# Decoder layer: self-attention, cross-attention and a routed mixture of experts

A Trainium2 kernel in raw Bass, and a series of changes to it. Each change is traced through the code, then its result is given.

The kernel runs one decoder layer over eight 128-row tiles: local self-attention, cross-attention with folded weights, and shared and routed experts in two chunks of four tiles. Each engine has its own hand-ordered stream of small steps, and semaphores, counted per tile, fold unit or expert, are what orders one engine against another. TensorE transposes and multiplies into PSUM banks, ScalarE copies and exponentiates out of them, VectorE does maxima, residuals and routing, and Pool builds constants, normalises and splits weights. The bank `T1` is shared by several users (transposed tiles, logits, router weights, combine rows), and `T1_TURNS` lists the order in which they take it after the last `copy_qkT`, each TensorE write waiting for the ScalarE read of the turn before.

## The inputs

The reference program's inputs, by name, type and shape:

~~~text
x: float32 [4, 256, 128]
ctx_1024: float32 [4, 64, 128]
L0_attn_w_qkv: float32 [128, 384]
L0_attn_ln_w: float32 [128]
L0_attn_w_proj: float32 [128, 128]
L0_xattn_ln_gamma: float32 [128]
L0_xattn_ln_beta: float32 [128]
L0_xattn_w_q: float32 [128, 1024]
L0_xattn_w_kv: float32 [128, 2048]
L0_xattn_w_out: float32 [1024, 128]
L0_xattn_b_out: float32 [128]
L0_xattn_gate: float32 [1]
L0_ffn_router_w: float32 [16, 128]
L0_ffn_bias: float32 [16]
L0_ffn_gate_w: float32 [16, 128, 128]
L0_ffn_up_w: float32 [16, 128, 128]
L0_ffn_down_w: float32 [16, 128, 128]
L0_ffn_sh_gate_w: float32 [128, 256]
L0_ffn_sh_up_w: float32 [128, 256]
L0_ffn_sh_down_w: float32 [256, 128]
~~~

## The kernel

This version passes the check below. Parts that the changes do not touch are left out, as marked.

~~~python
from contextlib import ExitStack
import concourse.bass as bass
from concourse import mybir
F32 = mybir.dt.float32
F32R = mybir.dt.float32r
ALU = mybir.AluOpType
ACT = mybir.ActivationFunctionType
AX = mybir.AxisListType
P = 128
QUAD = 32
def decoder_layer(
    nc: bass.Bass,
    x_in: bass.AP,
    ctx_in: bass.AP,
    w_qkv: bass.AP,
    ln_w: bass.AP,
    w_proj: bass.AP,
    gamma: bass.AP,
    beta: bass.AP,
    w_q: bass.AP,
    w_kv: bass.AP,
    w_out: bass.AP,
# ... lines 23 to 33 left out
):
    B, T, D = x_in.shape
    NT = B * T // P
    TPB = T // P
    LS = 32
    HD = 8
    H1 = D // HD
    NR = 4
    NG = P // LS
    HR = H1 // NR
    VA = HR * (HD + 1)
    CTX = ctx_in.shape[1]
    INNER = w_q.shape[1]
    DH = 64
    H2 = INNER // DH
    NPAIR = H2 // 2
    E, _, F = gate_w.shape
    NSH = sh_gate_w.shape[1] // F
    NE = E + NSH
    NGRP = 4
    EPG = E // NGRP
    TOPK = 4
    CHUNK = 512
    NCH = B * T // CHUNK
    TPC = CHUNK // P
    SPREAD = 4
    LOADS = 4
    LN_EPS = 1e-5
    RMS_EPS = 1e-6
    NEG = -3.0e38
    assert D == P and F == P and CTX == 64 and HR == 4 and NR * QUAD == P and LS == QUAD
    with ExitStack() as ctx:
        def sb(name, shape, dt=F32):
            return ctx.enter_context(nc.sbuf_tensor(name, shape, dt))
        def sem(name):
            return ctx.enter_context(nc.semaphore(name))
        bank = [ctx.enter_context(nc.psum_tensor(f"bank{i}", [P, 512], F32)) for i in range(4, 8)]
        wide = ctx.enter_context(nc.psum_tensor("wide", [P, 4, 512], F32))
# ... lines 72 to 157 left out
        w_rows = nc.dram_tensor("w_rows", (NCH, P // 2, P), F32, kind="Internal").ap()
# ... lines 159 to 178 left out
        stored = sem("stored")
        zeroed = sem("zeroed")
        vbd_zero = sem("vbd_zeroed")
        k2_zero = sem("k2_zeroed")
# ... lines 183 to 185 left out
        nm_s = [sem(f"nmean{i}") for i in range(3)]
        ident_r = sem("ident_ready")
        const_r = sem("const_ready")
        headsel_r = sem("headsel_ready")
# ... lines 190 to 207 left out
        qkTp_s = sem("qk_transposed")
        qkT_s = sem("qkT_copied")
        kbd_s = sem("kbd_built")
        S1_s = sem("scores1")
# ... lines 212 to 225 left out
        f_copied = sem("fold_copied")
        xn2T_s = sem("xn2T_copied")
        S2_s = sem("scores2")
        mx2_s = sem("max2")
# ... lines 230 to 239 left out
        wsplit_lo = sem("w_lo")
        x3T_s = sem("x3T_copied")
        x3hi_s = sem("x3hi")
        x3lo_s = sem("x3lo")
        rwT_p = sem("rw_transposed")
        rwT_s = sem("rwT_copied")
        lg_s = sem("logits")
        eneg_s = sem("exp_logits")
        route = sem("route_step")
        comb_s = sem("combine_ready")
# ... lines 250 to 253 left out
        y_s = sem("down_done")
        awp_s = sem("weighted_by_pool")
        awv_s = sem("weighted_by_vector")
        rowsT_s = sem("weight_rows_transposed")
        rows_s = sem("weight_rows_copied")
        yc_s = sem("y_copied")
        yt_s = sem("y_turned")
        fin_s = sem("summed")
        T1, QK, FOLD, PV = bank[4], bank[5], bank[6], bank[7]
        VCOL, QKTCOL = P, 2 * P
        OUT2 = bank[5]
        PT2 = [bank[6], bank[7]]
        NK = NE * NCH
        ONE_PAIR = 4
        BY_VECTOR = ()
        def routed(k):
            return NE * (k // NE) + NSH <= k
        def weighted(k):
            same = [n for n in range(k + 1) if routed(n) and (n in BY_VECTOR) == (k in BY_VECTOR)]
            return (awv_s if k in BY_VECTOR else awp_s), len(same)
        def loads_before(k):
            return sum(routed(n) for n in range(k))
        def up_bank(k):
            return 2 if k < ONE_PAIR else 2 * ((k - ONE_PAIR) % 2)
        def bank_user(k):
            same = [n for n in range(k) if up_bank(n) == up_bank(k)]
            return same[-1] if same else None
        def gu_of(n):
            return gu_shared[:, n, :, :] if n < NSH else gu_routed[:, n - NSH, :, :]
        def dn_of(n):
            return dn_shared[:, n, :] if n < NSH else dn_routed[(n - NSH) * 2 // E][:, (n - NSH) % (E // 2), :]
        T1_TURNS = [("rw", 0), ("xn2", 0), ("xn2", 1), ("xn2", 2), ("xn2", 3), ("xn2", 4), ("x3", 0),
                    ("logits", 0), ("xn2", 5), ("x3", 1), ("logits", 1), ("xn2", 6), ("x3", 2), ("logits", 2),
                    ("xn2", 7), ("x3", 3), ("logits", 3), ("x3", 4), ("logits", 4), ("x3", 5), ("logits", 5),
                    ("x3", 6), ("logits", 6), ("x3", 7), ("logits", 7), ("rows", 0), ("rows", 1)]
        def t1_read(turn):
            kind, t = turn
            return {"xn2": xn2T_s, "x3": x3T_s, "logits": eneg_s, "rw": rwT_s, "rows": rows_s}[kind], t + 1
        def t1_free(kind, t):
            n = T1_TURNS.index((kind, t))
            return t1_read(T1_TURNS[n - 1]) if n else (qkT_s, NT)
        def scores_bank(t):
            return 2 * (t % 2) if t < TPC else 0
        UNITS = [("ctx", 0), ("wq", 0), ("wq", 1)] + [(kind, j) for j in range(NPAIR - 1) for kind in ("kv", "A")] + \
            [("kv", NPAIR - 1), ("A", NPAIR - 1)] + [("VW", j) for j in range(NPAIR)]
        unit_no = {u: n for n, u in enumerate(UNITS)}
        def fold_bank(u):
            return QK if u[0] == "VW" and u[1] % 2 == 1 else FOLD
        block = ctx.enter_context(nc.Block())
        @block.sync
        def _(sp):
            xt = x_in.rearrange("b (n p) d -> (b n) p d", p=P)
            ot = out.rearrange("b (n p) d -> (b n) p d", p=P)
            def load_x(a, b):
                sp.dma_start(x[:, a:b, :], xt[a:b].rearrange("n p d -> p n d")).then_inc(x_in_s[a], 16)
            def load_spread(k):
                c, e = k // NE, k % NE - NSH
                r = loads_before(k)
                if e == 0:
                    sp.wait_ge(rows_st, 16 * (c + 1))
                if r < SPREAD:
                    sp.wait_ge(f_copied, unit_no[("kv", NPAIR - 1)] + 1)
                else:
                    used = [n for n in range(k) if routed(n)][r - SPREAD]
                    sp.wait_ge(*weighted(used))
                sp.dma_start(spread[:, r % SPREAD, :, :],
                             w_rows[c].rearrange("(t e) q -> e t q", e=E)[e].partition_broadcast(P)
                             ).then_inc(sp_l[r % SPREAD], 16)
            def store_rows(c):
                sp.wait_ge(rows_s, c + 1)
                sp.dma_start(w_rows[c], w_rows_sb[0:TPC * E, c, :]).then_inc(rows_st, 16)
            def store_out(c):
                sp.wait_ge(fin_s, c + 1)
                sp.dma_start(ot[TPC * c:TPC * (c + 1)].rearrange("n p d -> p n d"),
                             x[:, TPC * c:TPC * (c + 1), :]).then_inc(stored, 16)
# ... lines 329 to 369 left out
        def _(pool):
# ... lines 371 to 378 left out
            def norm_p2(t):
                pool.wait_ge(rs2_s, t + 1)
                pool.tensor_tensor(p2[:, t % 3, :, :], p2[:, t % 3, :, :],
                                   rs2[:, t % 2, :].unsqueeze(2).to_broadcast([P, H2, CTX]), ALU.mult).then_inc(pn2_s, 1)
            def norm_apply(n, t):
                pool.wait_ge(rstd_s[n], t + 1)
                if t >= 2:
                    pool.wait_ge(xT_s[n], t - 1)
                pool.wait_ge(nm_s[n], t + 1)
                pool.tensor_scalar(xn[:, n, t % 2, :], x[:, t, :], nmean[:, n, t, :], rstd[:, n, t, :],
                                   ALU.add, ALU.mult).then_inc(xn_s[n], 1)
            pool.memset(half[:, :], -0.5).then_inc(zeroed, 1)
            pool.memset(ident[:, :], 0.0).then_inc(zeroed, 1)
            pool.memset(causal[:, :], 0.0).then_inc(zeroed, 1)
            pool.memset(headsel[:, :], 1.0).then_inc(zeroed, 1)
            pool.memset(lower[:, :, :], 1.0).then_inc(zeroed, 1)
            pool.memset(keep[:, :, :], 1.0).then_inc(zeroed, 1)
            pool.memset(zero_col[:, :], 0.0).then_inc(zeroed, 1)
            pool.memset(qmask[:, :], 0.0).then_inc(zeroed, 1)
            pool.wait_ge(zeroed, 8)
            pool.affine_select(out=ident[:, :], in_=ident[:, :], compare_op=ALU.not_equal, fill=1.0, base=0,
                               pattern=[[-1, P]], channel_multiplier=1).then_inc(ident_r, 1)
            norm_scale(0, 0, 1.0, LN_EPS)
            norm_scale(0, 1, 1.0, LN_EPS)
# ... lines 403 to 424 left out
            def build_kbd(t):
                pool.wait_ge(qkT_s, t + 1)
                if t == 0:
                    pool.wait_ge(hm_r, 2)
# ... lines 429 to 435 left out
            def late_constants():
                pool.affine_select(out=lower[:, :, :], in_=lower[:, :, :], compare_op=ALU.is_gt, fill=0.0, base=0,
                                   pattern=[[1, NGRP], [-1, NGRP]], channel_multiplier=0).then_inc(late_r, 1)
                pool.memset(keep[:, :, 0:1], 0.0).then_inc(late_r, 1)
                pool.memset(ones_row[:, :], 1.0).then_inc(bo_r, 1)
            def rms(t):
                pool.wait_ge(ss_s, 2 * (t + 1))
                pool.tensor_scalar(ms[:, t, :], ss[:, t, :], 1.0 / D, RMS_EPS, ALU.mult, ALU.add).then_inc(ms_s, 1)
                pool.wait_ge(ms_s, t + 1)
                pool.tensor_tensor(rqk[:, t, :], ms[:, t, :], half[:, :], ALU.pow).then_inc(rqk_s, 1)
            def zero_v2(j):
                pool.memset(v2[:, j, :, :, :], 0.0).then_inc(v2_zero, 1)
            def scale_bias():
                pool.wait_ge(tg_r, 1)
                pool.wait_ge(row_l, 16)
                pool.tensor_scalar(bias_out[:, :], row[:, :], tgate[0:1, :], None, ALU.mult).then_inc(bo_r, 1)
            def split_hi(n):
                pool.wait_ge(gu_l[0 if n < NSH else 1 + (n - NSH) * LOADS // E], 32)
                pool.tensor_tensor(gu_hi[:, n, :, :], gu_of(n),
                                   zero_col[:, :].unsqueeze(2).to_broadcast([P, 2, F]), ALU.add).then_inc(wsplit_hi, 1)
            def split_lo(n):
                pool.wait_ge(wsplit_hi, n + 1)
                pool.tensor_tensor(gu_lo[:, n, :, :], gu_of(n), gu_hi[:, n, :, :].bitcast(F32),
                                   ALU.subtract).then_inc(wsplit_lo, 1)
# ... lines 460 to 604 left out
        def _(sc):
            def gate_tanh():
                sc.wait_ge(rowb_r, 32)
                sc.activation(tgate[:, :], rowb[:, D + E:D + E + 1], ACT.Tanh).then_inc(tg_r, 1)
            def copy_xnT(t):
                sc.wait_ge(xT_s[0], t + 1)
                if t >= 2:
                    sc.wait_ge(v_s, t - 1)
                sc.copy(xnT[:, t % 2, :], T1[:, 0:P]).then_inc(xnT_s, 1)
            def squares(t):
                sc.wait_ge(qk_s, t + 1)
                for n in range(2):
                    if t >= 1:
                        sc.wait_ge(ss_s, 2 * t)
                    sc.activation(sq[:, n, :], QK[:, n * D:(n + 1) * D], ACT.Square,
                                  accum_out=ss[:, t, n:n + 1]).then_inc(ss_s, 1)
            def scale_qk(t):
                sc.wait_ge(rqk_s, t + 1)
                if t >= 2:
                    sc.wait_ge(qkTp_s, t - 1)
                for n in range(2):
                    sc.activation(qkn[:, t % 2, n, :], QK[:, n * D:(n + 1) * D], ACT.Copy,
                                  scale=rqk[:, t, n:n + 1]).then_inc(qkn_s, 1)
            def copy_qkT(t):
# ... lines 629 to 634 left out
                sc.activation(qkT[:, t % 2, :, :].rearrange("p n q -> p (n q)"), T1[:, QKTCOL:QKTCOL + 2 * P], ACT.Copy,
                              scale=lnw_col[:, :]).then_inc(qkT_s, 1)
            def exp1(t):
                sc.wait_ge(sub1_s, t + 1)
                if t >= 2:
                    sc.wait_ge(p1T_s, t - 1)
                sc.activation(p1[:, t % 2, :], s1[:, t % 2, :, :].rearrange("p h k -> p (h k)"),
                              ACT.Exp).then_inc(p1_s, 1)
            def copy_p1T(t):
                sc.wait_ge(p1T_s, t + 1)
                if t >= 1:
                    sc.wait_ge(y1_s, t)
                sc.copy(p1T[:, :, :].rearrange("p r q -> p (r q)"), PV[:, :]).then_inc(p1Tc_s, 1)
            def copy_yT(t):
                sc.wait_ge(yTp_s, t + 1)
                if t >= 1:
                    sc.wait_ge(o1_s, t)
                sc.copy(yT[:, :], PV[:, 2 * P:3 * P]).then_inc(yT_s, 1)
            def copy_fold(u):
                kind, j = u
                n = unit_no[u]
                sc.wait_ge(f_ready, n + 1)
                if kind == "ctx":
                    sc.copy(ctxT[:, :, :].rearrange("p b s -> p (b s)"), FOLD[:, 0:B * CTX]).then_inc(f_copied, 1)
                elif kind == "wq":
                    sc.activation(wqT[:, 4 * j:4 * j + 4, :].rearrange("p j d -> p (j d)"), FOLD[:, :], ACT.Copy,
                                  scale=float(DH) ** -0.5).then_inc(f_copied, 1)
                elif kind == "kv":
                    sc.wait_ge(v2_zero, j + 1)
                    for m, dst in enumerate((k2, v2)):
                        for h in range(2):
                            hs = slice(DH * h, DH * (h + 1))
                            last = sc.copy(dst[hs, j % 2 if m == 0 else j, :, h, :],
                                           FOLD[hs, m * B * CTX:(m + 1) * B * CTX].rearrange("p (b s) -> p b s", b=B))
                    last.then_inc(f_copied, 1)
                elif kind == "A":
                    sc.copy(qk_fold[:, :, j, :], FOLD[:, :].rearrange("p (b s) -> p b s", b=B)).then_inc(f_copied, 1)
                else:
                    sc.activation(vo_fold[:, j, :, :].rearrange("p b d -> p (b d)"), fold_bank(u), ACT.Copy,
                                  scale=tgate[:, :]).then_inc(f_copied, 1)
            def copy_xn2T(t):
                sc.wait_ge(xT_s[1], t + 1)
                if t == 0:
                    sc.wait_ge(small_l, 48)
                if t >= 2:
                    sc.wait_ge(S2_s, t - 1)
                sc.activation(xn2T[:, t % 2, :], T1[:, 0:P], ACT.Identity, scale=gamma_col[:, :],
                              bias=beta_col[:, :]).then_inc(xn2T_s, 1)
            def exp2(t):
                sc.wait_ge(sub2_s, t + 1)
                if t >= 3:
                    sc.wait_ge(p2T_s, 2 * (t - 2))
                sc.activation(p2[:, t % 3, :, :].rearrange("p h k -> p (h k)"),
                              s2[:, :, :].rearrange("p h k -> p (h k)"), ACT.Exp).then_inc(p2_s, 1)
            def copy_p2T(t, n):
                sc.wait_ge(p2T_s, 2 * t + n + 1)
                if t >= 1:
                    sc.wait_ge(o2_s, t)
                sc.copy(p2T[:, 4 * n:4 * n + 4, :].rearrange("p j q -> p (j q)"),
                        PT2[n if t < TPC else 1]).then_inc(p2Tc_s, 1)
            def copy_x3T(t):
                sc.wait_ge(xT_s[2], t + 1)
                if t >= 2:
                    sc.wait_ge(x3lo_s, t - 1)
                    sc.wait_ge(lg_s, t - 1)
                sc.copy(x3T[:, t % 2, :], T1[:, P:2 * P]).then_inc(x3T_s, 1)
                sc.wait_ge(x3T_s, t + 1)
                sc.copy(x3hi[:, t * P:(t + 1) * P], x3T[:, t % 2, :]).then_inc(x3hi_s, 1)
            def exp_logits(t):
                sc.wait_ge(lg_s, t + 1)
                sc.activation(eneg[:, t, :], T1[:, 2 * P:2 * P + E], ACT.Exp, scale=-1.0).then_inc(eneg_s, 1)
            def copy_rwT():
                sc.wait_ge(rwT_p, 1)
                sc.copy(rwT[:, :], T1[:, 3 * P:3 * P + E]).then_inc(rwT_s, 1)
            def copy_rows(c):
                sc.wait_ge(rowsT_s, c + 1)
                sc.copy(w_rows_sb[0:TPC * E, c, :], T1[0:TPC * E, 3 * P:4 * P]).then_inc(rows_s, 1)
            def silu(k):
                sc.wait_ge(h_s, k + 1)
                if k >= 2:
                    sc.wait_ge(g_s, k - 1)
                sc.activation(sil[:, k % 2, :], bank[up_bank(k)], ACT.Silu).then_inc(sil_s, 1)
            def copy_y(c):
                sc.wait_ge(y_s, NE * (c + 1))
                if c == 1:
                    sc.wait_ge(yt_s, 1)
                sc.copy(y_sb[:, :], (FOLD, PV)[c]).then_inc(yc_s, 1)
# ... lines 722 to 788 left out
            copy_fold(("A", 6))
            exp1(6)
            copy_fold(("kv", 7))
            copy_p1T(6)
            copy_rwT()
            copy_xn2T(0)
            copy_fold(("A", 7))
            copy_yT(6)
            exp1(7)
            copy_fold(("VW", 0))
            copy_xn2T(1)
            copy_p1T(7)
            copy_fold(("VW", 1))
            copy_yT(7)
            copy_fold(("VW", 2))
            exp2(0)
            copy_fold(("VW", 3))
            copy_xn2T(2)
            copy_fold(("VW", 4))
            copy_fold(("VW", 5))
            exp2(1)
            copy_fold(("VW", 6))
            copy_fold(("VW", 7))
            copy_xn2T(3)
            copy_p2T(0, 0)
            copy_p2T(0, 1)
            copy_xn2T(4)
            exp2(2)
            copy_p2T(1, 0)
            copy_p2T(1, 1)
            copy_x3T(0)
            exp_logits(0)
            copy_xn2T(5)
            exp2(3)
            copy_p2T(2, 0)
            copy_p2T(2, 1)
            copy_x3T(1)
            exp_logits(1)
            copy_xn2T(6)
            exp2(4)
            copy_p2T(3, 0)
            copy_p2T(3, 1)
            copy_x3T(2)
            exp_logits(2)
            copy_xn2T(7)
            exp2(5)
            copy_p2T(4, 0)
            copy_p2T(4, 1)
            copy_x3T(3)
            exp_logits(3)
            exp2(6)
            copy_p2T(5, 0)
            copy_p2T(5, 1)
            copy_x3T(4)
            exp_logits(4)
            exp2(7)
            copy_p2T(6, 0)
            copy_p2T(6, 1)
            copy_x3T(5)
            exp_logits(5)
            copy_p2T(7, 0)
            copy_p2T(7, 1)
            copy_x3T(6)
            exp_logits(6)
            copy_x3T(7)
            exp_logits(7)
            copy_rows(0)
            silu(0)
            silu(1)
            silu(2)
            silu(3)
            silu(4)
            silu(5)
            silu(6)
            silu(7)
            copy_rows(1)
# ... lines 865 to 895 left out
        def _(dve):
            def norm_stats(n, t):
                if n > 0:
                    dve.wait_ge((res1_s, res2_s)[n - 1], t + 1)
                else:
                    dve.wait_ge(x_in_s[(0, 1, 2, 2, 4, 4, 4, 4)[t]], 16)
                dve.bn_stats(stats[:, n, t % 2, :], x[:, t, :]).then_inc(bn_s[n], 1)
                dve.wait_ge(bn_s[n], t + 1)
                dve.bn_aggr(mv[:, n, t, :], stats[:, n, t % 2, :]).then_inc(mv_s[n], 1)
            def norm_apply(n, t):
                dve.wait_ge(rstd_s[n], min(t + 1, 4))
                if t >= 2:
                    dve.wait_ge(xT_s[n], t - 1)
                dve.tensor_scalar(xn[:, n, t % 2, :], x[:, t, :], mv[:, n, t, 0:1], rstd[:, n, t, :],
                                  ALU.subtract, ALU.mult).then_inc(xn_s[n], 1)
# ... lines 911 to 933 left out
            def max1_sub(t):
                s = s1[:, t % 2, :, :]
                dve.wait_ge(sm1_s, t + 1)
                dve.tensor_reduce(mx1[:, t % 2, :], s, AX.X, ALU.max).then_inc(mx1_s, 1)
                dve.wait_ge(mx1_s, t + 1)
                dve.tensor_tensor(s, s, mx1[:, t % 2, :].unsqueeze(2).to_broadcast([P, H1, LS]),
                                  ALU.subtract).then_inc(sub1_s, 1)
# ... lines 941 to 951 left out
            def residual1(t):
                dve.wait_ge(o1_s, t + 1)
                dve.tensor_tensor(x[:, t, :], PV[:, 3 * P:4 * P], x[:, t, :], ALU.add).then_inc(res1_s, 1)
# ... lines 955 to 964 left out
                                  ALU.subtract).then_inc(sub2_s, 1)
            def softmax2_sum(t):
                dve.wait_ge(p2_s, t + 1)
                dve.tensor_reduce(sum2[:, t % 2, :], p2[:, t % 3, :, :], AX.X, ALU.add).then_inc(sum2_s, 1)
                dve.wait_ge(sum2_s, t + 1)
                if t >= 2:
                    dve.wait_ge(pn2_s, t - 1)
                dve.reciprocal(rs2[:, t % 2, :], sum2[:, t % 2, :]).then_inc(rs2_s, 1)
            def residual2(t):
                dve.wait_ge(o2_s, t + 1)
                dve.wait_ge(xn_s[1], t + 1)
                dve.tensor_tensor(x[:, t, :], OUT2[:, 0:D], x[:, t, :], ALU.add).then_inc(res2_s, 1)
            def split_x3(t):
                dve.wait_ge(x3hi_s, t + 1)
                dve.tensor_tensor(x3lo[:, t * P:(t + 1) * P], x3T[:, t % 2, :],
                                  x3hi[:, t * P:(t + 1) * P].bitcast(F32), ALU.subtract).then_inc(x3lo_s, 1)
            step = [0]
            def then(ins):
                step[0] += 1
                ins.then_inc(route, 1)
            def all_before():
                dve.wait_ge(route, step[0])
            def views(ts):
                return (r_g[:, n, ts, :] for n in range(6))
            by_group = "p t (g a) -> p t g a"
            def tiles(c):
                return slice(c * TPC, (c + 1) * TPC), [P, TPC, E], [P, TPC, NGRP, NGRP]
            def biased_scores(c):
                ts, ev, gg = tiles(c)
                dve.wait_ge(eneg_s, ts.stop)
                dve.wait_ge(rowb_r, 32)
                dve.wait_ge(zeroed, 8)
                if step[0]:
                    all_before()
                then(dve.tensor_scalar(r_a[:, ts, :], eneg[:, ts, :], 1.0, None, ALU.add))
                all_before()
                then(dve.reciprocal(score[:, ts, :], r_a[:, ts, :]))
                all_before()
                then(dve.tensor_tensor(biased[:, ts, :], score[:, ts, :],
                                       rowb[:, D:D + E].unsqueeze(1).to_broadcast(ev), ALU.add))
            def group_scores(c):
                ts, ev, gg = tiles(c)
                gmax, cross, lmax, gs, rank, gpen = views(ts)
                pairs = biased[:, ts, :].rearrange("p t (g a b) -> p (t g) a b", g=NGRP, a=2)
                all_before()
                then(dve.tensor_tensor(r_p[:, ts, :, :].rearrange("p t g a -> p (t g) a"),
                                       pairs[:, :, :, 0], pairs[:, :, :, 1], ALU.add))
                then(dve.tensor_tensor(r_q[:, ts, :, :].rearrange("p t g a -> p (t g) a"),
                                       pairs[:, :, :, 0], pairs[:, :, :, 1], ALU.max))
                all_before()
                then(dve.tensor_tensor(gmax, r_p[:, ts, :, 0], r_p[:, ts, :, 1], ALU.max))
                then(dve.tensor_tensor(cross, r_q[:, ts, :, 0], r_q[:, ts, :, 1], ALU.add))
                all_before()
                then(dve.tensor_tensor(gs, gmax, cross, ALU.max))
            def rank_groups(c):
                ts, ev, gg = tiles(c)
                gmax, cross, lmax, gs, rank, gpen = views(ts)
                other = gs.unsqueeze(2).to_broadcast(gg)
                own = gs.unsqueeze(3).to_broadcast(gg)
                all_before()
                if c == 0:
                    dve.wait_ge(late_r, 2)
                then(dve.tensor_tensor(cmp_b[:, ts, :, :], other, own, ALU.is_gt))
# ... lines 1028 to 1085 left out
            def zero_vbd():
                dve.memset(vbd[:, :, :, :, :, :], 0.0).then_inc(vbd_zero, 1)
                dve.wait_ge(vbd_zero, 1)
                for h in range(HR):
                    dve.memset(vbd[QUAD * h:QUAD * (h + 1), :, :, :, h, HD:HD + 1], 1.0).then_inc(vbd_zero, 1)
            def head_mask():
                dve.wait_ge(headsel_r, 2)
                dve.tensor_reduce(hmask[:, :], headsel[:, :].rearrange("p (r h) -> p h r", r=NR), AX.X,
                                  ALU.add).then_inc(hm_r, 1)
                dve.wait_ge(hm_r, 1)
                dve.tensor_scalar(hmask[:, :], hmask[:, :], float(HD) ** -0.5, None, ALU.mult).then_inc(hm_r, 1)
            def zero_k2():
                for h in range(2):
                    dve.memset(k2[DH * h:DH * (h + 1), :, :, 1 - h, :], 0.0).then_inc(k2_zero, 1)
            def multiply(k):
                dve.wait_ge(sil_s, k + 1)
                dve.wait_ge(u_s, k + 1)
                if k >= 4:
                    dve.wait_ge(y_s, k - 3)
                dve.tensor_tensor(act[k % 4], sil[:, k % 2, :], bank[up_bank(k) + 1], ALU.mult).then_inc(g_s, 1)
# ... lines 1106 to 1113 left out
            def add_y(c):
                dve.wait_ge(yt_s, c + 1)
                xs = x[:, c * TPC:(c + 1) * TPC, :].rearrange("p t d -> p (t d)")
                dve.tensor_tensor(xs, QK, xs, ALU.add).then_inc(fin_s, 1)
# ... lines 1118 to 1254 left out
            multiply(16)
            multiply(17)
            multiply(18)
            multiply(19)
            multiply(20)
            multiply(21)
            multiply(22)
            multiply(23)
            add_y(0)
            multiply(24)
            multiply(25)
            multiply(26)
            multiply(27)
            multiply(28)
            multiply(29)
            multiply(30)
            multiply(31)
            multiply(32)
            multiply(33)
            multiply(34)
            multiply(35)
            add_y(1)
        @block.tensor
        def _(pe):
            def keep_busy(times):
                for _ in range(times):
                    pe.transpose(PV[:, 0:P], ident[:, :], ident[:, :])
            def transpose_xn(n, t, dst):
                pe.wait_ge(xn_s[n], t + 1)
                if n == 0 and t >= 1:
                    pe.wait_ge(qkT_s, t)
                if n >= 1:
                    pe.wait_ge(*t1_free(("xn2", "x3")[n - 1], t))
                pe.transpose(dst, xn[:, n, t % 2, :], ident[:, :]).then_inc(xT_s[n], 1)
            def project_qkv(t):
                pe.wait_ge(xnT_s, t + 1)
                if t == 0:
                    pe.wait_ge(wqkv_l, 16)
                if t >= 1:
                    pe.wait_ge(qkn_s, 2 * t)
                pe.matmul(QK[:, 0:2 * D], xnT[:, t % 2, :], wqkv_sb[:, 0:2 * D],
                          start=True, stop=True).then_inc(qk_s, 1)
            def project_v(t):
                wv = wqkv_sb[:, 2 * D:3 * D].rearrange("p (r h d) -> p r h d", r=NR, h=HR)
                for g in range(NG):
                    for h in range(HR):
                        last = pe.matmul(T1[QUAD * h:QUAD * (h + 1), VCOL + QUAD * g:VCOL + QUAD * (g + 1)],
                                         xnT[:, t % 2, LS * g:LS * (g + 1)], wv[:, :, h, :], start=True, stop=True)
                last.then_inc(v_s, 1)
            def transpose_qk(t):
                pe.wait_ge(qkn_s, 2 * (t + 1))
                pe.wait_ge(vbd_s, t + 1)
                for n in range(2):
                    last = pe.transpose(T1[:, QKTCOL + n * P:QKTCOL + (n + 1) * P], qkn[:, t % 2, n, :], ident[:, :])
                last.then_inc(qkTp_s, 1)
            def scores1(t):
                pe.wait_ge(qkT_s, t + 1)
                pe.wait_ge(kbd_s, t + 1)
                if t >= 1:
                    pe.wait_ge(sm1_s, t)
                for g in range(NG):
                    for r in range(NR):
                        rows = slice(QUAD * r, QUAD * (r + 1))
                        last = pe.matmul(wide[QUAD * g:QUAD * (g + 1), r, 0:P],
                                         qkT[rows, t % 2, 0, LS * g:LS * (g + 1)],
                                         kbd[rows, t % 2, g, :, :].rearrange("p h k -> p (h k)"), start=True, stop=True)
                last.then_inc(S1_s, 1)
            def transpose_p1(t):
                pe.wait_ge(p1_s, t + 1)
                if t >= 1:
                    pe.wait_ge(res1_s, t)
                for r in range(NR):
                    last = pe.transpose(PV[:, r * P:(r + 1) * P], p1[:, t % 2, r * P:(r + 1) * P], ident[:, :])
                last.then_inc(p1T_s, 1)
# ... lines 1329 to 1337 left out
            def project_y(t):
                pe.wait_ge(yn_s, t + 1)
                pe.transpose(PV[:, 2 * P:3 * P], yn[:, :, :].rearrange("p h d -> p (h d)"),
                             ident[:, :]).then_inc(yTp_s, 1)
            def project_out(t):
                if t == 0:
                    pe.wait_ge(wproj_l, 16)
                pe.wait_ge(yT_s, t + 1)
                pe.matmul(PV[:, 3 * P:4 * P], yT[:, :], wproj_sb[:, :], start=True, stop=True).then_inc(o1_s, 1)
            def fold(u, halves=(0, 1)):
                kind, j = u
                n = unit_no[u]
                dst = fold_bank(u)
                if halves[0] == 0 and kind == "VW" and j >= 1:
                    pe.wait_ge(f_copied, n - 1)
                elif halves[0] == 0 and n >= 1:
                    pe.wait_ge(f_copied, n)
                if kind == "ctx":
                    pe.wait_ge(ctx_l, 16)
                    for m in range(2):
                        last = pe.transpose(FOLD[:, m * P:(m + 1) * P], ctx_sb[:, m, :], ident[:, :])
                elif kind == "wq":
                    pe.wait_ge(wq_l, 16)
                    for m in range(2 * halves[0], 2 * halves[-1] + 2):
                        last = pe.transpose(FOLD[:, m * P:(m + 1) * P], wq_sb[:, (4 * j + m) * P:(4 * j + m + 1) * P],
                                            ident[:, :])
                elif kind == "kv":
                    pe.wait_ge(wkv_l, 16)
                    for m in range(2):
                        last = pe.matmul(FOLD[:, m * B * CTX:(m + 1) * B * CTX],
                                         wkv_sb[:, m * INNER + j * P:m * INNER + (j + 1) * P],
                                         ctxT[:, :, :].rearrange("p b s -> p (b s)"), start=True, stop=True)
                elif kind == "A":
                    pe.wait_ge(k2_zero, 2)
                    for m in halves:
                        bs = slice(m * B // 2, (m + 1) * B // 2)
                        last = pe.matmul(FOLD[:, m * B * CTX:(m + 1) * B * CTX], wqT[:, j, :],
                                         k2[:, j % 2, bs, :, :].rearrange("p b h s -> p (b h s)"),
                                         start=True, stop=True)
                else:
                    pe.wait_ge(wout_l, 16)
                    if j == 1:
# ... lines 1380 to 1385 left out
            def scores2(t):
                b = t // TPB
                pe.wait_ge(xn2T_s, t + 1)
                if t == 0:
                    pe.wait_ge(sm1_s, NT)
                    pe.wait_ge(f_copied, unit_no[("A", NPAIR - 1)] + 1)
                if t >= 2:
                    pe.wait_ge(sub2_s, t - 1 if t <= TPC else t)
                fold_b = qk_fold[:, b, :, :].rearrange("p j s -> p (j s)")
                for n in range(2):
                    last = pe.matmul(wide[:, scores_bank(t) + n, :], xn2T[:, t % 2, :], fold_b[:, n * 512:(n + 1) * 512],
                                     start=True, stop=True)
                last.then_inc(S2_s, 1)
            def transpose_p2(t, n):
                pe.wait_ge(pn2_s, t + 1)
                if t == 0 and n == 0:
                    pe.wait_ge(res1_s, NT)
                    pe.wait_ge(f_copied, len(UNITS))
                if t >= 1:
                    pe.wait_ge(p2Tc_s, 2 * t + n - 1 if t < TPC else 2 * t + n)
                for j in range(4):
                    m = 2 * (4 * n + j)
                    last = pe.transpose(PT2[n if t < TPC else 1][:, j * P:(j + 1) * P],
                                        p2[:, t % 3, m:m + 2, :].rearrange("p h k -> p (h k)"), ident[:, :])
                last.then_inc(p2T_s, 1)
            def output2(t, half_no):
                b = t // TPB
                pe.wait_ge(p2Tc_s, 2 * t + half_no + 1)
                if half_no == 0:
                    if t == 0:
                        pe.wait_ge(bo_r, 2)
                    if t >= 1:
                        pe.wait_ge(res2_s, t)
                    pe.matmul(OUT2[:, 0:D], ones_row[:, :], bias_out[:, :], start=True, stop=False)
                for j in range(half_no * NPAIR // 2, (half_no + 1) * NPAIR // 2):
                    last = pe.matmul(OUT2[:, 0:D], p2T[:, j, :], vo_fold[:, j, b, :],
                                     start=False, stop=(j == NPAIR - 1))
                if half_no == 1:
                    last.then_inc(o2_s, 1)
            def logits(t):
                pe.wait_ge(x3T_s, t + 1)
                if t == 0:
                    pe.wait_ge(rwT_s, 1)
                pe.wait_ge(*t1_free("logits", t))
                pe.matmul(T1[:, 2 * P:2 * P + E], x3T[:, t % 2, :], rwT[:, :], start=True, stop=True).then_inc(lg_s, 1)
            def transpose_rw():
                pe.wait_ge(rw_l, 16)
                pe.wait_ge(*t1_free("rw", 0))
                pe.transpose(T1[:, 3 * P:3 * P + E], rw_sb[:, :], ident[0:E, 0:E]).then_inc(rwT_p, 1)
            def transpose_rows(c):
                pe.wait_ge(comb_s, c + 1)
                pe.wait_ge(*t1_free("rows", c))
                pe.transpose(T1[0:TPC * E, 3 * P:4 * P], combine[:, c * TPC:(c + 1) * TPC, :]
                             .rearrange("p t e -> p (t e)"), ident[:, :]).then_inc(rowsT_s, 1)
            def product(m, k):
                c, n = k // NE, k % NE
                lo, hi = gu_lo[:, n, m, :], gu_hi[:, n, m, :]
                cols = slice(c * CHUNK, (c + 1) * CHUNK)
                dst = bank[up_bank(k) + m]
                pe.matmul(dst, lo, x3hi[:, cols], start=True, stop=False)
                pe.matmul(dst, hi, x3lo[:, cols], start=False, stop=False)
                return pe.matmul(dst, hi, x3hi[:, cols], start=False, stop=True)
            def gate(k):
                c, n = k // NE, k % NE
                pe.wait_ge(wsplit_lo, n + 1)
                if n == 0:
                    pe.wait_ge(x3lo_s, TPC * (c + 1))
                if bank_user(k) is not None:
                    pe.wait_ge(sil_s, bank_user(k) + 1)
                else:
                    pe.wait_ge(sub2_s, NT if up_bank(k) == 0 else TPC)
                product(0, k).then_inc(h_s, 1)
            def up(k):
                if bank_user(k) is not None:
                    pe.wait_ge(g_s, bank_user(k) + 1)
                product(1, k).then_inc(u_s, 1)
            def down(k):
                c, n = k // NE, k % NE
                if k == 0:
                    pe.wait_ge(dn_l, 16)
                    pe.wait_ge(p2Tc_s, 2 * TPC - 1)
                if k == NE:
                    pe.wait_ge(p2Tc_s, 2 * NT)
                if routed(k):
                    if k == NSH:
                        pe.wait_ge(dn_l, 48)
                    pe.wait_ge(*weighted(k))
                    rhs = aw[k % 3]
                else:
                    pe.wait_ge(g_s, k + 1)
                    rhs = act[k % 4]
                pe.matmul((FOLD, PV)[c], dn_of(n), rhs, start=(n == 0), stop=(n == NE - 1)).then_inc(y_s, 1)
            def turn_y(c):
                pe.wait_ge(yc_s, c + 1)
                pe.wait_ge(*((res2_s, NT) if c == 0 else (fin_s, 1)))
                for m in range(TPC):
                    last = pe.transpose(QK[:, m * D:(m + 1) * D], y_sb[:, m * P:(m + 1) * P], ident[:, :])
                last.then_inc(yt_s, 1)
            pe.wait_ge(ident_r, 1)
            keep_busy(14)
            transpose_xn(0, 0, T1[:, 0:P])
            project_qkv(0)
            project_v(0)
            fold(("ctx", 0))
            keep_busy(10)
            transpose_qk(0)
            fold(("wq", 0), halves=(0,))
            transpose_xn(0, 1, T1[:, 0:P])
            fold(("wq", 0), halves=(1,))
            fold(("wq", 1))
            project_qkv(1)
            project_v(1)
            fold(("kv", 0))
            scores1(0)
            transpose_qk(1)
            fold(("A", 0), halves=(0,))
            transpose_xn(0, 2, T1[:, 0:P])
            fold(("A", 0), halves=(1,))
            project_qkv(2)
            project_v(2)
            fold(("kv", 1))
            transpose_p1(0)
            scores1(1)
            values1(0)
            transpose_qk(2)
            fold(("A", 1), halves=(0,))
            transpose_xn(0, 3, T1[:, 0:P])
            fold(("A", 1), halves=(1,))
            project_y(0)
            project_qkv(3)
# ... lines 1516 to 1611 left out
            output2(1, 0)
            logits(0)
            transpose_xn(1, 5, T1[:, 0:P])
            output2(1, 1)
# ... lines 1616 to 1619 left out
            output2(2, 0)
            logits(1)
            transpose_xn(1, 6, T1[:, 0:P])
            output2(2, 1)
# ... lines 1624 to 1627 left out
            output2(3, 0)
            logits(2)
            transpose_xn(1, 7, T1[:, 0:P])
            output2(3, 1)
# ... lines 1632 to 1635 left out
            output2(4, 0)
            logits(3)
            output2(4, 1)
            transpose_p2(5, 0)
# ... lines 1640 to 1642 left out
            output2(5, 1)
            logits(4)
            transpose_p2(6, 0)
            transpose_p2(6, 1)
            output2(6, 0)
            transpose_xn(2, 5, T1[:, P:2 * P])
            output2(6, 1)
            logits(5)
            transpose_p2(7, 0)
            transpose_p2(7, 1)
            output2(7, 0)
            transpose_xn(2, 6, T1[:, P:2 * P])
            output2(7, 1)
            logits(6)
            gate(0)
            up(0)
            transpose_xn(2, 7, T1[:, P:2 * P])
            logits(7)
            transpose_rows(0)
            gate(1)
# ... lines 1663 to 1770 left out
_INS = ["x", "ctx_1024", "L0_attn_w_qkv", "L0_attn_ln_w", "L0_attn_w_proj", "L0_xattn_ln_gamma", "L0_xattn_ln_beta",
# ... lines 1772 to 1774 left out
def kernel(**inputs):
# ... lines 1776 to 1781 left out
    for name in _INS:
        a = _np.ascontiguousarray(inputs[name])
        arrays[f"in_{name}_dram"] = a
        args.append(nc.dram_tensor(f"in_{name}_dram", a.shape, _mybir.dt.from_np(a.dtype), kind="ExternalInput").ap())
    out = nc.dram_tensor("out_dram", inputs["x"].shape, F32, kind="ExternalOutput").ap()
    decoder_layer(nc, *args, out)
    r = _run(nc, [arrays], core_ids=[0])
    return r.results[0]["out_dram"]
~~~

## The check

Each version is built for the chip and then run in the instruction-level simulator with its race detector on. The run must end, and the outputs must be finite and agree with the reference within bounds. A version can fail by a data race (a PSUM bank conflict among them), a semaphore race, a deadlock, NaN or inf, wrong values, a read of memory that it has not written, or a refusal by the build. The simulator fills memory that was never written with NaN and refuses most reads of bytes that still belong to an earlier tile.

## Change 1, to the kernel above

This one passes the check and is taken as given; some later changes start from it.

~~~diff
--- before.py
+++ after.py
@@ -1426,11 +1426,12 @@
                 pe.wait_ge(x3T_s, t + 1)
                 if t == 0:
                     pe.wait_ge(rwT_s, 1)
-                pe.wait_ge(*t1_free("logits", t))
+                if t >= 1:
+                    pe.wait_ge(eneg_s, t)
                 pe.matmul(T1[:, 2 * P:2 * P + E], x3T[:, t % 2, :], rwT[:, :], start=True, stop=True).then_inc(lg_s, 1)
             def transpose_rw():
                 pe.wait_ge(rw_l, 16)
-                pe.wait_ge(*t1_free("rw", 0))
+                pe.wait_ge(qkT_s, NT)
                 pe.transpose(T1[:, 3 * P:3 * P + E], rw_sb[:, :], ident[0:E, 0:E]).then_inc(rwT_p, 1)
             def transpose_rows(c):
                 pe.wait_ge(comb_s, c + 1)
~~~

## Change 2, on top of change 1

~~~diff
--- before.py
+++ after.py
@@ -817,20 +817,20 @@
             copy_p2T(1, 0)
             copy_p2T(1, 1)
             copy_x3T(0)
+            copy_xn2T(5)
             exp_logits(0)
-            copy_xn2T(5)
             exp2(3)
             copy_p2T(2, 0)
             copy_p2T(2, 1)
             copy_x3T(1)
+            copy_xn2T(6)
             exp_logits(1)
-            copy_xn2T(6)
             exp2(4)
             copy_p2T(3, 0)
             copy_p2T(3, 1)
             copy_x3T(2)
+            copy_xn2T(7)
             exp_logits(2)
-            copy_xn2T(7)
             exp2(5)
             copy_p2T(4, 0)
             copy_p2T(4, 1)
@@ -1283,8 +1283,10 @@
                 pe.wait_ge(xn_s[n], t + 1)
                 if n == 0 and t >= 1:
                     pe.wait_ge(qkT_s, t)
-                if n >= 1:
-                    pe.wait_ge(*t1_free(("xn2", "x3")[n - 1], t))
+                if n == 1:
+                    pe.wait_ge(*((qkT_s, NT) if t == 0 else (xn2T_s, t)))
+                if n == 2 and t >= 1:
+                    pe.wait_ge(x3T_s, t)
                 pe.transpose(dst, xn[:, n, t % 2, :], ident[:, :]).then_inc(xT_s[n], 1)
             def project_qkv(t):
                 pe.wait_ge(xnT_s, t + 1)
@@ -1435,7 +1437,7 @@
                 pe.transpose(T1[:, 3 * P:3 * P + E], rw_sb[:, :], ident[0:E, 0:E]).then_inc(rwT_p, 1)
             def transpose_rows(c):
                 pe.wait_ge(comb_s, c + 1)
-                pe.wait_ge(*t1_free("rows", c))
+                pe.wait_ge(*((rwT_s, 1) if c == 0 else (rows_s, 1)))
                 pe.transpose(T1[0:TPC * E, 3 * P:4 * P], combine[:, c * TPC:(c + 1) * TPC, :]
                              .rearrange("p t e -> p (t e)"), ident[:, :]).then_inc(rowsT_s, 1)
             def product(m, k):
~~~

ScalarE runs `copy_xn2T(5)`, `(6)` and `(7)` before `exp_logits(0)`, `(1)` and `(2)`, and `transpose_xn` and `transpose_rows` wait on earlier readers of their own `T1` columns instead of on `t1_free`. Two things are to be checked: whether no TensorE write into `T1` meets a ScalarE read still under way there, and whether the new ScalarE order can be served by TensorE's order without a circular wait.

`copy_rwT` reads `T1[:, 3 * P:3 * P + E]` on all 128 partitions after one wait, `rwT_p` at 1. In the version it starts from, `transpose_xn(1, 0, ...)` waited through `t1_free("xn2", 0)` for `rwT_s` at 1, so it stands after `transpose_rw` on TensorE and followed that read. Now it waits for `xn_s[1]` and for `qkT_s` at 8, which `transpose_rw` had already met. `copy_rwT` raises only `rwT_s`, and the next ScalarE step, `copy_xn2T(0)`, waits for this very transpose. Nothing orders the write of `T1[:, 0:P]` against the read. The Trainium skill's page "PSUM — Partial Sum Buffer" counts this as a collision even at disjoint columns.

`copy_xn2T(5)` needs `transpose_xn(1, 5, ...)`, which follows `logits(0)`. Neither waits for `eneg_s`. `logits(1)` and `logits(2)` wait for `eneg_s` at 1 and 2, which ScalarE raises before it comes to `copy_xn2T(6)` and `copy_xn2T(7)`, so the new order closes no circle.

`transpose_rows(0)` also stops waiting for `exp_logits(7)`, but it stands after `logits(7)`, far behind `copy_rwT`. The version races on `T1`.

Verdict: it fails with a data race.

Result: the version failed with a data race.

~~~text
PsumBankConflict: PSUM bank conflict (core 0): Activation READ(bank4) and the earlier PE WRITE(bank4) both use PSUM bank 0, partitions 0-31, and nothing orders them: the earlier instruction is PE instruction #490 and engine Activation is only synchronized with PE instructions through #489. Two engines may not access one 2048-byte PSUM bank within the same 32-partition quadrant at the same time, reads included and whether or not their bytes overlap (here partitions 0-127 on PE and 0-127 on Activation): the bank is one single-ported RAM per partition and the hardware does not arbitrate. On trn2 the NEFF runs to completion and NRT reports TRAINIUM_NC_ERROR_TYPE_PSUM_COLLISION (NRT_EXEC_COMPLETED_WITH_ERR, code 1004), a colliding read can return corrupted data and a colliding Activation or DVE write is mostly dropped; measured for every pairing of a PE write, an Activation read or write and a DVE read or write in one block, clean across quadrants and across banks. Order the two with a semaphore wait, or put them on different banks. (neuron-cc's scheduler fences such pairs, in a pass concourse does not run; Tile serializes the accesses to each PSUM bank.)
[cut]
~~~

## Change 3, on top of change 1

~~~diff
--- before.py
+++ after.py
@@ -282,16 +282,6 @@
             return gu_shared[:, n, :, :] if n < NSH else gu_routed[:, n - NSH, :, :]
         def dn_of(n):
             return dn_shared[:, n, :] if n < NSH else dn_routed[(n - NSH) * 2 // E][:, (n - NSH) % (E // 2), :]
-        T1_TURNS = [("rw", 0), ("xn2", 0), ("xn2", 1), ("xn2", 2), ("xn2", 3), ("xn2", 4), ("x3", 0),
-                    ("logits", 0), ("xn2", 5), ("x3", 1), ("logits", 1), ("xn2", 6), ("x3", 2), ("logits", 2),
-                    ("xn2", 7), ("x3", 3), ("logits", 3), ("x3", 4), ("logits", 4), ("x3", 5), ("logits", 5),
-                    ("x3", 6), ("logits", 6), ("x3", 7), ("logits", 7), ("rows", 0), ("rows", 1)]
-        def t1_read(turn):
-            kind, t = turn
-            return {"xn2": xn2T_s, "x3": x3T_s, "logits": eneg_s, "rw": rwT_s, "rows": rows_s}[kind], t + 1
-        def t1_free(kind, t):
-            n = T1_TURNS.index((kind, t))
-            return t1_read(T1_TURNS[n - 1]) if n else (qkT_s, NT)
         def scores_bank(t):
             return 2 * (t % 2) if t < TPC else 0
         UNITS = [("ctx", 0), ("wq", 0), ("wq", 1)] + [(kind, j) for j in range(NPAIR - 1) for kind in ("kv", "A")] + \
@@ -817,14 +807,14 @@
             copy_p2T(1, 0)
             copy_p2T(1, 1)
             copy_x3T(0)
+            copy_xn2T(5)
             exp_logits(0)
-            copy_xn2T(5)
             exp2(3)
             copy_p2T(2, 0)
             copy_p2T(2, 1)
             copy_x3T(1)
+            copy_xn2T(6)
             exp_logits(1)
-            copy_xn2T(6)
             exp2(4)
             copy_p2T(3, 0)
             copy_p2T(3, 1)
@@ -1283,8 +1273,10 @@
                 pe.wait_ge(xn_s[n], t + 1)
                 if n == 0 and t >= 1:
                     pe.wait_ge(qkT_s, t)
-                if n >= 1:
-                    pe.wait_ge(*t1_free(("xn2", "x3")[n - 1], t))
+                if n == 1:
+                    pe.wait_ge(*((qkT_s, NT) if t == 0 else (xn2T_s, t)))
+                if n == 2 and t >= 1:
+                    pe.wait_ge(x3T_s, t)
                 pe.transpose(dst, xn[:, n, t % 2, :], ident[:, :]).then_inc(xT_s[n], 1)
             def project_qkv(t):
                 pe.wait_ge(xnT_s, t + 1)
@@ -1435,7 +1427,7 @@
                 pe.transpose(T1[:, 3 * P:3 * P + E], rw_sb[:, :], ident[0:E, 0:E]).then_inc(rwT_p, 1)
             def transpose_rows(c):
                 pe.wait_ge(comb_s, c + 1)
-                pe.wait_ge(*t1_free("rows", c))
+                pe.wait_ge(*((rwT_s, 1) if c == 0 else (rows_s, 1)))
                 pe.transpose(T1[0:TPC * E, 3 * P:4 * P], combine[:, c * TPC:(c + 1) * TPC, :]
                              .rearrange("p t e -> p (t e)"), ident[:, :]).then_inc(rowsT_s, 1)
             def product(m, k):
@@ -1482,7 +1474,6 @@
                 for m in range(TPC):
                     last = pe.transpose(QK[:, m * D:(m + 1) * D], y_sb[:, m * P:(m + 1) * P], ident[:, :])
                 last.then_inc(yt_s, 1)
-            pe.wait_ge(ident_r, 1)
             keep_busy(14)
             transpose_xn(0, 0, T1[:, 0:P])
             project_qkv(0)
~~~

The `T1_TURNS` helpers go, `transpose_xn` and `transpose_rows` get per-column waits, two `copy_xn2T` calls move before `exp_logits`, and TensorE's opening wait on `ident_r` is removed. Two things are to be checked: whether every write into `T1` still follows the reads it could disturb, and whether `ident` is fully written before the first `keep_busy` reads it.

`transpose_xn(1, 0, ...)` now waits for `xn_s[1]` and for `qkT_s` at `NT`. The version it starts from waited there for `rwT_s` at 1, the end of `copy_rwT`, which reads `T1[:, 3 * P:3 * P + E]` in the same bank. That write and read are therefore unordered. The fault lies far down TensorE's stream, after all eight `copy_qkT` steps, and another is met before it.

Pool writes `ident` twice: `pool.memset(ident[:, :], 0.0)`, its second fill, and then, after `pool.wait_ge(zeroed, 8)`, the `affine_select` that raises `ident_r`. `keep_busy(14)` issues fourteen transposes that read `ident` as both operands, with no wait inside. With `pe.wait_ge(ident_r, 1)` gone they open TensorE's stream. The Trainium skill's page "Trainium Architecture — The Big Picture" says that engines synchronise only through semaphores, and none stands between these reads and Pool's memset in either direction. Their products go to `PV[:, 0:P]`, which `transpose_p1(0)` overwrites, but the unordered access to `ident` is itself a data race.

Verdict: it fails with a data race.

Result: the version failed with a data race.

~~~text
RaceCondition: Single-core race (core 0)
WRITE(ident) without proper synchronization with prior op READ(ident) which is PE instruction #7, but this WRITE is only synchronized with PE instructions through #0.
Prior Instruction I-1848 :  PE Matmult out=[dt.float32@bank7_set:[[512, 128], [1, 128]]] in=[dt.float32@ident_set:[[128, 128], [1, 128]], dt.float32@ident_set:[[128, 128], [1, 128]]] start_tensor_calc=True stop_tensor_calc=True is_transpose=True tile_size=(128, 128) tile_position=(0, 0) 
Current Instruction I-162 :  PL Memset out=[dt.float32@ident_set:[[128, 128], [1, 128]]] mode=Const constant=0  update:S[zeroed]++1
~~~

## Change 4, on top of change 1

~~~diff
--- before.py
+++ after.py
@@ -282,16 +282,6 @@
             return gu_shared[:, n, :, :] if n < NSH else gu_routed[:, n - NSH, :, :]
         def dn_of(n):
             return dn_shared[:, n, :] if n < NSH else dn_routed[(n - NSH) * 2 // E][:, (n - NSH) % (E // 2), :]
-        T1_TURNS = [("rw", 0), ("xn2", 0), ("xn2", 1), ("xn2", 2), ("xn2", 3), ("xn2", 4), ("x3", 0),
-                    ("logits", 0), ("xn2", 5), ("x3", 1), ("logits", 1), ("xn2", 6), ("x3", 2), ("logits", 2),
-                    ("xn2", 7), ("x3", 3), ("logits", 3), ("x3", 4), ("logits", 4), ("x3", 5), ("logits", 5),
-                    ("x3", 6), ("logits", 6), ("x3", 7), ("logits", 7), ("rows", 0), ("rows", 1)]
-        def t1_read(turn):
-            kind, t = turn
-            return {"xn2": xn2T_s, "x3": x3T_s, "logits": eneg_s, "rw": rwT_s, "rows": rows_s}[kind], t + 1
-        def t1_free(kind, t):
-            n = T1_TURNS.index((kind, t))
-            return t1_read(T1_TURNS[n - 1]) if n else (qkT_s, NT)
         def scores_bank(t):
             return 2 * (t % 2) if t < TPC else 0
         UNITS = [("ctx", 0), ("wq", 0), ("wq", 1)] + [(kind, j) for j in range(NPAIR - 1) for kind in ("kv", "A")] + \
@@ -817,20 +807,20 @@
             copy_p2T(1, 0)
             copy_p2T(1, 1)
             copy_x3T(0)
+            copy_xn2T(5)
             exp_logits(0)
-            copy_xn2T(5)
             exp2(3)
             copy_p2T(2, 0)
             copy_p2T(2, 1)
             copy_x3T(1)
+            copy_xn2T(6)
             exp_logits(1)
-            copy_xn2T(6)
             exp2(4)
             copy_p2T(3, 0)
             copy_p2T(3, 1)
             copy_x3T(2)
+            copy_xn2T(7)
             exp_logits(2)
-            copy_xn2T(7)
             exp2(5)
             copy_p2T(4, 0)
             copy_p2T(4, 1)
@@ -993,7 +983,6 @@
                 ts, ev, gg = tiles(c)
                 dve.wait_ge(eneg_s, ts.stop)
                 dve.wait_ge(rowb_r, 32)
-                dve.wait_ge(zeroed, 8)
                 if step[0]:
                     all_before()
                 then(dve.tensor_scalar(r_a[:, ts, :], eneg[:, ts, :], 1.0, None, ALU.add))
@@ -1283,8 +1272,10 @@
                 pe.wait_ge(xn_s[n], t + 1)
                 if n == 0 and t >= 1:
                     pe.wait_ge(qkT_s, t)
-                if n >= 1:
-                    pe.wait_ge(*t1_free(("xn2", "x3")[n - 1], t))
+                if n == 1:
+                    pe.wait_ge(*((qkT_s, NT) if t == 0 else (xn2T_s, t)))
+                if n == 2 and t >= 1:
+                    pe.wait_ge(x3T_s, t)
                 pe.transpose(dst, xn[:, n, t % 2, :], ident[:, :]).then_inc(xT_s[n], 1)
             def project_qkv(t):
                 pe.wait_ge(xnT_s, t + 1)
@@ -1435,7 +1426,7 @@
                 pe.transpose(T1[:, 3 * P:3 * P + E], rw_sb[:, :], ident[0:E, 0:E]).then_inc(rwT_p, 1)
             def transpose_rows(c):
                 pe.wait_ge(comb_s, c + 1)
-                pe.wait_ge(*t1_free("rows", c))
+                pe.wait_ge(*((rwT_s, 1) if c == 0 else (rows_s, 1)))
                 pe.transpose(T1[0:TPC * E, 3 * P:4 * P], combine[:, c * TPC:(c + 1) * TPC, :]
                              .rearrange("p t e -> p (t e)"), ident[:, :]).then_inc(rowsT_s, 1)
             def product(m, k):
@@ -1482,7 +1473,6 @@
                 for m in range(TPC):
                     last = pe.transpose(QK[:, m * D:(m + 1) * D], y_sb[:, m * P:(m + 1) * P], ident[:, :])
                 last.then_inc(yt_s, 1)
-            pe.wait_ge(ident_r, 1)
             keep_busy(14)
             transpose_xn(0, 0, T1[:, 0:P])
             project_qkv(0)
~~~

The `T1_TURNS` helpers give way to per-column waits, three `copy_xn2T` calls move before `exp_logits`, and the waits on `zeroed` in `biased_scores` and on `ident_r` at TensorE's start are removed. Two things are to be checked: whether `ident` is complete before the first `keep_busy` reads it, and whether every write into `T1` follows the reads it could disturb.

`ident` has two writers on Pool, one after the other: `pool.memset(ident[:, :], 0.0)`, which raises `zeroed`, and the `affine_select` after `pool.wait_ge(zeroed, 8)`, which raises `ident_r`. `keep_busy` holds only `pe.transpose(PV[:, 0:P], ident[:, :], ident[:, :])`. Once `pe.wait_ge(ident_r, 1)` is removed, `keep_busy(14)` is the first thing TensorE does, with no semaphore wait in front of it. Pool for its part reaches the memset without waiting for TensorE. Fourteen reads of `ident` can thus run before or during its zero fill, and the buffer is raced at the very start of both streams. The results land in `PV[:, 0:P]`, later overwritten by `transpose_p1(0)`, yet the reads themselves are unordered.

For `T1`, `transpose_xn(1, 0, ...)` now asks for `qkT_s` at `NT` in place of `rwT_s` at 1, so its write is not ordered after `copy_rwT`, which reads the same bank. This second fault comes later, since `qkT_s` must first count eight tiles. The dropped `zeroed` wait in `biased_scores` comes later still.

Verdict: it fails with a data race.

Result: the version failed with a data race.

~~~text
RaceCondition: Single-core race (core 0)
WRITE(ident) without proper synchronization with prior op READ(ident) which is PE instruction #7, but this WRITE is only synchronized with PE instructions through #0.
Prior Instruction I-1846 :  PE Matmult out=[dt.float32@bank7_set:[[512, 128], [1, 128]]] in=[dt.float32@ident_set:[[128, 128], [1, 128]], dt.float32@ident_set:[[128, 128], [1, 128]]] start_tensor_calc=True stop_tensor_calc=True is_transpose=True tile_size=(128, 128) tile_position=(0, 0) 
Current Instruction I-162 :  PL Memset out=[dt.float32@ident_set:[[128, 128], [1, 128]]] mode=Const constant=0  update:S[zeroed]++1
~~~

## Change 5, to the kernel above

~~~diff
--- before.py
+++ after.py
@@ -993,7 +993,6 @@
                 ts, ev, gg = tiles(c)
                 dve.wait_ge(eneg_s, ts.stop)
                 dve.wait_ge(rowb_r, 32)
-                dve.wait_ge(zeroed, 8)
                 if step[0]:
                     all_before()
                 then(dve.tensor_scalar(r_a[:, ts, :], eneg[:, ts, :], 1.0, None, ALU.add))
~~~

`biased_scores` no longer waits for `zeroed` to reach 8 before VectorE starts the routing steps. Two things are to be checked: whether everything `biased_scores` itself reads is covered by `eneg_s`, `rowb_r` and `route`, and whether later routing steps that read Pool-filled buffers such as `lower` and `keep` are ordered after all their writes through `late_r`.

`biased_scores(c)` reads `eneg[:, ts, :]`, which `exp_logits` writes with one `eneg_s` per tile; the wait asks for `ts.stop`, 4 for the first chunk and 8 for the second. `rowb[:, D:D + E]` is behind `rowb_r` at 32. `r_a` and `score` are VectorE's own results, and `all_before()` waits on `route` between each write and the next read. None of the eight buffers counted by `zeroed` appears there.

`late_constants` raises `late_r` once after the `affine_select` on `lower` and once after the memset of `keep[:, :, 0:1]`. `rank_groups` waits for `late_r` at 2 when `c == 0`, ahead of its comparison, so both are done. Their first fills with 1.0 end before `pool.wait_ge(zeroed, 8)` lets Pool go on. The same wait stands before the `affine_select` that raises `ident_r`, and TensorE's stream opens on `ident_r`. `eneg_s` depends on `lg_s` from TensorE, so `eneg_s` at 4 already implies all eight fills, and the removed wait added no order.

Verdict: it passes the check.

Result: the version passed the check.

## Change 6, to the kernel above

~~~diff
--- before.py
+++ after.py
@@ -1430,11 +1430,11 @@
                 pe.matmul(T1[:, 2 * P:2 * P + E], x3T[:, t % 2, :], rwT[:, :], start=True, stop=True).then_inc(lg_s, 1)
             def transpose_rw():
                 pe.wait_ge(rw_l, 16)
-                pe.wait_ge(*t1_free("rw", 0))
+                pe.wait_ge(qkT_s, NT)
                 pe.transpose(T1[:, 3 * P:3 * P + E], rw_sb[:, :], ident[0:E, 0:E]).then_inc(rwT_p, 1)
             def transpose_rows(c):
                 pe.wait_ge(comb_s, c + 1)
-                pe.wait_ge(*t1_free("rows", c))
+                pe.wait_ge(*((rwT_s, 1) if c == 0 else (rows_s, 1)))
                 pe.transpose(T1[0:TPC * E, 3 * P:4 * P], combine[:, c * TPC:(c + 1) * TPC, :]
                              .rearrange("p t e -> p (t e)"), ident[:, :]).then_inc(rowsT_s, 1)
             def product(m, k):
~~~

`transpose_rw` waits for `qkT_s` to reach `NT`, and `transpose_rows` waits for `rwT_s` or `rows_s` to reach 1, in place of `t1_free`. Two things are to be checked: whether `transpose_rows(0)` leaves undisturbed any read of `T1` that `exp_logits` has yet to finish, and whether the last `copy_qkT` read of `T1` ends before `transpose_rw` writes.

TensorE's stream prints `transpose_xn(2, 7, T1[:, P:2 * P])`, `logits(7)`, `transpose_rows(0)` in that order. `exp_logits(7)` waits for `lg_s` at 8, so it starts reading `T1[:, 2 * P:2 * P + E]` only once `logits(7)` has finished, just when TensorE comes to `transpose_rows(0)`. That transpose now waits for `comb_s` at 1 and `rwT_s` at 1. The first concerns tiles 0 to 3, whose `biased_scores(0)` asks for `eneg_s` at 4; the second was met by `copy_rwT` long before. The lookup `t1_free("rows", 0)` had given `eneg_s` at 8, the turn `("logits", 7)`. `logits(7)` itself waits for `x3T_s` at 8 and `eneg_s` nowhere, so `exp_logits(7)` is left uncovered.

The write goes to columns from `3 * P` on partitions from 0 up, and the read covers all 128 partitions of the same bank. By the Trainium skill's page "PSUM — Partial Sum Buffer", disjoint columns still collide.

`transpose_rw` asks for `qkT_s` at 8, one per `copy_qkT`, so all those reads have ended. The race on `T1` at `transpose_rows(0)` remains.

Verdict: it fails with a data race.

Result: the version failed with a data race.

~~~text
PsumBankConflict: PSUM bank conflict (core 0): PE WRITE(bank4) and the earlier Activation READ(bank4) both use PSUM bank 0, partitions 0-31, and nothing orders them: the earlier instruction is Activation instruction #181 and engine PE is only synchronized with Activation instructions through #179. Two engines may not access one 2048-byte PSUM bank within the same 32-partition quadrant at the same time, reads included and whether or not their bytes overlap (here partitions 0-127 on Activation and 0-63 on PE): the bank is one single-ported RAM per partition and the hardware does not arbitrate. On trn2 the NEFF runs to completion and NRT reports TRAINIUM_NC_ERROR_TYPE_PSUM_COLLISION (NRT_EXEC_COMPLETED_WITH_ERR, code 1004), a colliding read can return corrupted data and a colliding Activation or DVE write is mostly dropped; measured for every pairing of a PE write, an Activation read or write and a DVE read or write in one block, clean across quadrants and across banks. Order the two with a semaphore wait, or put them on different banks. (neuron-cc's scheduler fences such pairs, in a pass concourse does not run; Tile serializes the accesses to each PSUM bank.)
[cut]
~~~
